# A change to a kernel

A Trainium2 kernel in raw Bass. Each change is traced through the code before it is run; then its result is given, and at the end why.

## The inputs

The reference program's inputs, by name, type and shape:

~~~text
x: float32 [32, 256, 256]
ctx_1024: float32 [32, 77, 256]
g_xattn: float32 [2]
g_ffn: float32 [2]
L0_xattn_Wq: float32 [256, 256]
L0_xattn_bq: float32 [256]
L0_xattn_Wkv: float32 [512, 256]
L0_xattn_bkv: float32 [512]
L0_xattn_Wo: float32 [256, 256]
L0_xattn_bo: float32 [256]
L0_ffn_w_freq_real: float32 [256, 256]
L0_ffn_w_freq_imag: float32 [256, 256]
L0_ffn_bias: float32 [256]
L1_xattn_wq: float32 [256, 256]
L1_xattn_wk: float32 [256, 256]
L1_xattn_wv: float32 [256, 256]
L1_xattn_wo: float32 [256, 256]
L1_xattn_rel_bias: float32 [32, 16]
L1_ffn_gate_w: float32 [8, 256]
L1_ffn_w_up: float32 [8, 512, 256]
L1_ffn_w_down: float32 [8, 256, 512]
L1_ffn_expert_bias: float32 [8]
~~~

## The kernel

This version passes the check below. Parts that the changes do not touch are left out, as marked.

~~~python
import math
from contextlib import ExitStack, contextmanager
import numpy as np
import concourse.bass as bass
from concourse import mybir
F32, F32R, BF16 = mybir.dt.float32, mybir.dt.float32r, mybir.dt.bfloat16
U32, I32 = mybir.dt.uint32, mybir.dt.int32
ALU, ACT, AX = mybir.AluOpType, mybir.ActivationFunctionType, mybir.AxisListType
P = 128
B, T, D = 32, 256, 256
S = 77
H, DH = 16, 16
G, HG = 2, 8
NC, NK = T // P, D // P
S0, S1 = 64, S - 64
NJ = HG // 2
MAIN, REST = HG * S0, HG * S1
KEYS = MAIN + REST
VW = DH + 1
GV = HG * VW
E, HID = 8, 512
NH = HID // P
TOK = B * T
PAIRS = B // 2
CAP = TOK + P
IDLE = E * CAP
NT = 2 * TOK // P + E
DEEP = 8
ROW = D + 1
EPS = 1e-5
LINE = T + S - 1
# ... lines 32 to 34 left out
    rp = np.abs(distance)
    exact = nb // 2
    ratio = np.log(np.maximum(rp, 1).astype(np.float32) / np.float32(exact))
    large = exact + (ratio / np.float32(math.log(most / exact)) * np.float32(nb - exact)).astype(np.int32)
    return (distance > 0) * nb + np.where(rp < exact, rp, np.minimum(large, nb - 1))
def constants():
    p = np.arange(P)
    ident = np.eye(P)
    head_of_dim = p[:, None] // DH == np.arange(HG)
# ... lines 44 to 51 stand in the diff
    hot[buckets(S - 1 - k), k] = 1
    a = 2 * np.pi * (np.outer(np.arange(D), np.arange(D)) % D) / D
    f = np.float32
    return {
        "c_ident": ident.astype(f), "c_head_of_dim": head_of_dim.astype(f), "c_head_of_rest": head_of_rest.astype(f),
        "c_expand": expand.astype(f), "c_before": before.astype(f), "c_hot": hot.astype(f),
        "c_cos": np.cos(a).astype(f), "c_sin": np.sin(a).astype(f),
    }
WQ0, WK0, WO0, WQ1, WK1, WO1, WF, WV0, WV1 = range(9)
WQ, WK, WO = (WQ0, WQ1), (WK0, WK1), (WO0, WO1)
def build(nc, a, out):
    acc = out
    sorted_rows = nc.dram_tensor("sorted_rows", [IDLE + P, ROW], F32, kind="Internal").ap()
    bias_line = nc.dram_tensor("bias_line", [H, LINE], F32, kind="Internal").ap()
# ... lines 66 to 68 left out
    def sbuf(ctx, name, shape, dt=F32):
        return ctx.enter_context(nc.sbuf_tensor(name, shape, dt))
    with keep:
        sems = {}
        def sem(name):
            if name not in sems:
                sems[name] = keep.enter_context(nc.semaphore(name))
            return sems[name]
        bank = [keep.enter_context(nc.psum_tensor(f"bank{i}", [P, 512], F32)) for i in range(5, 8)]
        sc = keep.enter_context(nc.psum_tensor("scores", [P, 5, 512], F32))
        bankA, bankB, bankC = bank
        ident = sbuf(keep, "ident", [P, P])
# ... lines 81 to 85 left out
        sb1 = lambda name, shape, dt=F32: sbuf(part1, name, shape, dt)
# ... lines 87 to 91 left out
        head_of_dim = sb1("head_of_dim", [P, HG])
        head_of_rest = sb1("head_of_rest", [P, HG])
        expand = sb1("expand", [P, KEYS], F32R)
        ident_b = sb1("ident_b", [P, P], BF16)
        ident_r = sb1("ident_r", [P, P], F32R)
# ... lines 97 to 105 left out
        table = sb1("table", [32, H])
        rows_each = sb1("rows_each", [P, NC])
        half_power = sb1("half_power", [P, NC])
        bias_hi = sb1("bias_hi", [P, G, NJ + 1, T], F32R)
        bias_lo = sb1("bias_lo", [P, G, NJ + 1, T], F32R)
        bias_t = sb1("bias_t", [P, NC, G, KEYS], BF16)
# ... lines 112 to 117 left out
        var = [sb1(f"var{u}", [P, NC]) for u in range(2)]
        rstd = [sb1(f"rstd{u}", [P, NC]) for u in range(2)]
        t_hi = [sb1(f"t_hi{u}", [P, NK, T], F32R) for u in range(2)]
        t_lo = [sb1(f"t_lo{u}", [P, NK, T], F32R) for u in range(2)]
        q_hi = [sb1(f"q_hi{u}", [P, G, T], F32R) for u in range(2)]
        q_lo = [sb1(f"q_lo{u}", [P, G, T], F32R) for u in range(2)]
        ctx = [sb1(f"ctx{u}", [P, NK, S]) for u in range(2)]
        c_hi = sb1("c_hi", [P, NK, 2, 2 * S0 + REST], F32R)
        c_lo = sb1("c_lo", [P, NK, 2, 2 * S0 + REST], F32R)
# ... lines 127 to 141 stand in the diff
        e1 = sb1("e1", [P, NC, E])
        score = sb1("score", [P, NC, E])
        biased = sb1("biased", [P, NC, E])
        top = sb1("top", [P, NC, E])
        top_i = sb1("top_i", [P, NC, E], U32)
        top_f = sb1("top_f", [P, NC, 2])
        hot = sb1("hot", [P, 2, NC, E])
        hot_s = sb1("hot_s", [P, 2, NC, E])
# ... lines 150 to 161 left out
        tiles_i = sb1("tiles_i", [P, E], I32)
        tiles_f = sb1("tiles_f", [P, E])
        until = sb1("until", [P, E])
        shift = sb1("shift", [P, E])
        step_of = sb1("step_of", [P, E])
        tile_no, rows_f, expert_f, past = (xn[0][:].rearrange("p c d -> p (c d)")[0:1, NT:2 * NT], xn[0][:].rearrange("p c d -> p (c d)")[0:1, 0:NT], xn[1][:].rearrange("p c d -> p (c d)")[0:1, 0:NT],
                                  xn[1][:].rearrange("p c d -> p (c d)")[0:1, NT:2 * NT])
        zero_rows = sb1("zero_rows", [P, ROW])
# ... lines 170 to 177 stand in the diff
                   (WQ1, "L1_xattn_wq"), (WK1, "L1_xattn_wk"), (WO1, "L1_xattn_wo"), (WV1, "L1_xattn_wv"))
        rflat = [r[:].rearrange("p j c d -> p (j c d)") for r in routed]
# ... lines 180 to 188 stand in the diff
        line_sb = vflat[0:H, 2600:2600 + LINE]
        bias_t_rest_f = vflat[:, 2048:2048 + NC * G * REST].rearrange("p (c g h s) -> p c g h s", c=NC, g=G, h=HG)
        bank_ht = (sc[:, 4], bankC[:])
        SMALL = 16 * 16
        TABLES = 16 * (2 + HG + 4 * NC)
        LINKS = 52
        TOKEN_BANKS = ((0, 0), (0, 1), (G, 0), (1, 0), (1, 1))
        def view(t, offset, dims, part0=0, parts=P):
            row = t[:].ap[0][0]
            return bass.AP(t, part0 * row + offset, [[row, parts], *dims])
# ... lines 199 to 206 left out
        ids = [sb2(f"ids{i}", [P, 1], U32) for i in range(DEEP)]
        xt_hi = [sb2(f"xt_hi{i}", [P, NK, P], F32R) for i in range(2)]
        xt_lo = [sb2(f"xt_lo{i}", [P, NK, P], F32R) for i in range(2)]
        relu = [sb2(f"relu{i}", [P, HID]) for i in range(2)]
        h = [sb2(f"h{i}", [P, HID]) for i in range(2)]
        ht_hi = [sb2(f"ht_hi{i}", [P, NH, P], F32R) for i in range(2)]
        ht_lo = [sb2(f"ht_lo{i}", [P, NH, P], F32R) for i in range(2)]
        y = [sb2(f"y{i}", [P, D]) for i in range(DEEP)]
# ... lines 215 to 221 stand in the diff
            return t[0] * per + (t[1] * per + more)
        def wait(engine, name, value):
            if not isinstance(value, int) or value > 0:
                engine.wait_ge(sem(name), value)
        def half(do, a, early, slots):
            def fill(slot):
                for stage, *args in slots.get(slot, ()):
                    do[stage](*args)
# ... lines 230 to 234 left out
            do["by_token"](*a, 2)
            do["join_max"](*a, 0)
            do["queries_low"](*a, 0)
            do["by_token"](*a, 3)
            do["by_token"](*a, 4)
            do["join_max"](*a, 1)
            if early:
                do["queries_low"](*a, 1)
            fill(3)
# ... lines 244 to 259 stand in the diff
            do["sums"](*a, 0, 1)
            fill(8)
            do["sums"](*a, 1, 0)
            fill(9)
            do["sums"](*a, 1, 1)
            fill(10)
        def steps(*parts):
            return {n: [step for part in parts for step in part.get(n, ())] for n in range(1, 11)}
# ... lines 268 to 282 left out
        def part1_order(do, fori):
            every = ("queries", "by_token", "join_max", "queries_low", "turn_max", "by_key", "exp", "sums", "turn", "turn_low", "output",
                     "norm", "ffn", "gate", "choose", "columns", "weights", "places", "stats0", "spread", "weigh", "send", "split_ctx", "keys", "values",
# ... lines 286 to 291 left out
            def third_half(t, more):
                n = (t[0], t[1] + 1)
                half(do, (0, t, 1), False, steps(ffn_steps(1, t), spread_steps(1, 1, t), {
                    5: [("split_ctx", 0, n), ("split_ctx", 1, n)], 7: [("keys", 0, n)]} if more else {}))
            def fourth_half(t, more):
                n = (t[0], t[1] + 1)
                extra = (spread_steps(0, 0, n), {3: [("keys", 1, n)], 5: [("values", 0, n)], 7: [("values_rest", 0, n)]},
# ... lines 299 to 308 left out
            for l in range(2):
                do["keys"](l, start)
# ... lines 311 to 341 left out
        def in_order(fori, up, x_turn, down, h_turn):
            def step(k, j, end=None):
                if end is None or j + 1 < end:
                    up(k, j + 1)
                if end is None or j + 2 < end:
# ... lines 347 to 364 left out
        def _(sp):
            small = [
                (ident[:], a["c_ident"]), (head_of_dim[:], a["c_head_of_dim"]), (head_of_rest[:], a["c_head_of_rest"]),
# ... lines 368 to 379 left out
            with nc.allow_non_contiguous_dma(reason="two small biases"):
                for dst, src in small:
                    sp.dma_start(dst, src).then_inc(sem("small_in"), 16)
            sp.dma_start(fft_in[:, 0], a["c_cos"].rearrange("(k p) n -> p k n", p=P)).then_inc(sem("fft_in"), 16)
            sp.dma_start(fft_in[:, 1], a["c_sin"].rearrange("(k p) n -> p k n", p=P)).then_inc(sem("fft_in"), 16)
            sp.dma_start(fft_in[:, 2], a["L0_ffn_w_freq_real"].rearrange("(k p) n -> p k n", p=P)).then_inc(sem("fft_in"), 16)
            sp.dma_start(fft_in[:, 3], a["L0_ffn_w_freq_imag"].rearrange("(k p) n -> p k n", p=P)).then_inc(sem("fft_in"), 16)
            for w, name in WEIGHTS:
                sp.dma_start(w_raw[w], a[name].rearrange("(k p) n -> p k n", p=P)).then_inc(sem("w_in"), 16)
# ... lines 389 to 394 left out
            for e in range(2):
                sp.dma_start(bias_f[e * S0:(e + 1) * S0],
                             bass.AP(line, e * LINE, [[1, S0], [2 * LINE, G * NJ], [1, T]])).then_inc(sem("tab_in"), 16)
            for hh in range(HG):
                sp.dma_start(bias_rest_f[hh * S1:(hh + 1) * S1],
                             bass.AP(line, hh * LINE + S0, [[1, S1], [HG * LINE, G], [1, T]])).then_inc(sem("tab_in"), 16)
            for c in range(NC):
                for g in range(G):
                    start = g * HG * LINE + c * P
                    sp.dma_start(bias_t_f[:, c, g], bass.AP(line, start, [[1, P], [LINE, HG], [1, S0]])).then_inc(sem("tab_in"), 16)
                    sp.dma_start(bias_t_rest_f[:, c, g], bass.AP(line, start + S0, [[1, P], [LINE, HG], [1, S1]])).then_inc(sem("tab_in"), 16)
# ... lines 406 to 409 left out
            def loads(t):
                for u in range(2):
                    wait(sp, f"c_hi_ready{u}", num(t, 1, 0))
                    wait(sp, f"c_lo_ready{u}", num(t, 1, 0))
                    sp.dma_start(ctx[u][:], a["ctx_t"][bass.ds(num(t, 2, u), 1), :, :]
                                 .rearrange("b (k p) s -> p (b k) s", p=P)).then_inc(sem(f"ctx_in{u}"), 16)
            def load_x(u, t):
                wait(sp, f"x_added{u}", num(t, 3, 0))
                sp.dma_start(x[u][:], a["x_rows"][bass.ds(num(t, 2 * T, u * T), T), :]
                             .rearrange("(c p) d -> p c d", p=P)).then_inc(sem(f"x_in{u}"), 16)
            def store_x(u, t):
                sp.wait_ge(sem(f"x_added{u}"), num(t, 3, 3))
                sp.dma_start(acc[bass.ds(num(t, 2 * T, u * T), T), :].rearrange("(c p) d -> p c d", p=P), x_end[:])\
# ... lines 423 to 440 left out
            def load(k, j):
# ... lines 442 to 445 left out
                row = sp.value_load(tile_table[0:1, bass.ds(k * DEEP + j, 1)], min_val=0, max_val=IDLE)
                sp.dma_start(xe[j % DEEP][:], sorted_rows[bass.ds(row, P), :]).then_inc(sem(f"xe_in{j % DEEP}"), 16)
            for j in range(DEEP):
                load(0, j)
            with sp.Fori(0, NT // DEEP - 1) as k:
                for j in range(DEEP):
                    load(k, DEEP + j)
        @block.gpsimd
        def _(pool):
            pool.memset(half_power[:], -0.5).then_inc(sem("consts"), 1)
            pool.memset(rows_each[:], float(T)).then_inc(sem("consts"), 1)
# ... lines 457 to 463 stand in the diff
                      allow_small_or_imprecise_dtypes=True).then_inc(sem("consts"), 1)
            pool.iota(run[:], pattern=[[CAP, E]], base=0, channel_multiplier=0,
                      allow_small_or_imprecise_dtypes=True).then_inc(sem("consts"), 1)
            pool.iota(token_id[:], pattern=[[P, NC]], base=0, channel_multiplier=1,
                      allow_small_or_imprecise_dtypes=True).then_inc(sem("consts"), 1)
            pool.iota(tile_table[:, 0:NT], pattern=[[1, NT]], base=0, channel_multiplier=0).then_inc(sem("consts"), 1)
            pool.iota(own_row[:], pattern=[[0, 1]], base=0, channel_multiplier=1,
                      allow_small_or_imprecise_dtypes=True).then_inc(sem("consts"), 1)
# ... lines 472 to 479 left out
            for e in range(2):
                for l in range(2):
                    for u in range(2):
                        pool.memset(view(vb, (l * 2 + u) * G * NJ * GV + e * VW + DH,
                                         [[NJ * GV, G], [GV + 2 * VW, NJ], [1, 1]], e * S0, S0), 1.0).then_inc(sem("v_ones"), 1)
                pool.wait_ge(sem("v_ones"), 4 * (e + 1))
            pool.wait_ge(sem("small_in"), SMALL)
            for l in range(2):
                for u in range(2):
                    for g in range(G):
                        pool.tensor_copy(vr[:, l, u, g, :, DH], head_of_rest[0:REST, :]).then_inc(sem("v_ones"), 1)
            def split_ctx(u, t):
                pool.wait_ge(sem(f"c_hi_ready{u}"), num(t, 1, 1))
                pool.tensor_tensor(c_lo[:, :, u, 0:2 * S0].rearrange("p k (e s) -> p k e s", e=2),
                                  ctx[u][:, :, None, 0:S0].to_broadcast([P, NK, 2, S0]),
                                  c_hi[:, :, u, 0:2 * S0].rearrange("p k (e s) -> p k e s", e=2), ALU.subtract)
                pool.tensor_tensor(c_lo[:, :, u, 2 * S0:].rearrange("p k (h s) -> p k h s", h=HG),
                                  ctx[u][:, :, None, S0:S].to_broadcast([P, NK, HG, S1]),
                                  c_hi[:, :, u, 2 * S0:].rearrange("p k (h s) -> p k h s", h=HG), ALU.subtract)\
                   .then_inc(sem(f"c_lo_ready{u}"), 1)
            def pow_var(s, u, t):
                pool.wait_ge(sem(f"var_ready{u}"), num(t, 4, s + 1))
                pool.tensor_tensor(rstd[u][:], var[u][:], half_power[:], ALU.pow).then_inc(sem(f"rstd_ready{u}"), 1)
            def norm(s, u, t):
                if s < 2:
                    pool.wait_ge(sem(f"xn_ready{u}"), num(t, 4, s + 1))
                    pool.tensor_tensor(x[u][:], x[u][:], (bo_row, ffn_row)[s][:, None, :].to_broadcast([P, NC, D]), ALU.add)\
                        .then_inc(sem(f"x_biased{u}"), 1)
            def spread(l, u, t, n):
# ... lines 509 to 521 stand in the diff
                pool.wait_ge(sem(f"hot_ready{u}"), num(t, 1, 1))
                wait(pool, f"routed_ready{u}", num(t, 1, 0))
                wait(pool, f"scattered{u}", num(t, 64, 0))
                for j in range(2):
                    last = pool.tensor_tensor(hot_s[:, j], hot[:, j], score[:], ALU.mult)
                last.then_inc(sem(f"halved{u}"), 1)
                step = 1
                for width in (4, 2):
                    pool.wait_ge(sem(f"halved{u}"), num(t, 3, step))
# ... lines 531 to 550 left out
            pool.wait_ge(sem("consts"), 12)
# ... lines 552 to 574 left out
        def _(act):
            act.wait_ge(sem("small_in"), SMALL)
            act.activation(gates[:], gates[:], ACT.Tanh).then_inc(sem("gates_ready"), 1)
            act.activation(expand[:], expand_raw, ACT.Copy).then_inc(sem("small_copied"), 1)
            act.activation(ident_r[:], ident[:], ACT.Copy).then_inc(sem("small_copied"), 1)
            act.activation(ident_b[:], ident[:], ACT.Copy).then_inc(sem("small_copied"), 1)
            act.activation(before_b[:], before_f[:], ACT.Copy).then_inc(sem("small_copied"), 1)
            act.activation(wg_hi[:], wg_raw[:], ACT.Copy).then_inc(sem("small_copied"), 1)
            act.wait_ge(sem("w_in"), 16 * len(WEIGHTS))
            act.wait_ge(sem("gates_ready"), 1)
            for w, _name in WEIGHTS:
                scale = gates[:, WO.index(w):WO.index(w) + 1] if w in WO else 1.0
                act.activation(w_hi[:, w], w_raw[w], ACT.Copy, scale=scale).then_inc(sem("w_hi_ready"), 1)
            act.wait_ge(sem("wf_sum"), 1)
            act.activation(w_hi[:, WF], wf_full, ACT.Copy).then_inc(sem("w_hi_ready"), 1)
            act.wait_ge(sem("tab_in"), TABLES)
            act.activation(bias_hi[:, :, 0:NJ, :], bias_f[:].rearrange("p (g j) t -> p g j t", g=G), ACT.Copy).then_inc(sem("bias_hi_ready"), 1)
            act.activation(bias_hi[0:REST, :, NJ, :], bias_rest_f, ACT.Copy).then_inc(sem("bias_hi_ready"), 1)
            act.activation(bias_t[:, :, :, 0:MAIN], bias_t_f.rearrange("p c g h s -> p c g (h s)"), ACT.Copy).then_inc(sem("bias_t_ready"), 1)
            act.activation(bias_t[:, :, :, MAIN:KEYS], bias_t_rest_f.rearrange("p c g h s -> p c g (h s)"), ACT.Copy).then_inc(sem("bias_t_ready"), 1)
            act.wait_ge(sem("setup_vec"), 1)
            act.activation(mark_act[:], gates[:, 0:1], ACT.Copy).then_inc(sem("setup_act"), 1)
            def split_ctx(u, t):
                act.wait_ge(sem(f"ctx_in{u}"), num(t, 16, 16))
                if u == 0:
                    wait(act, "v_done1", num(t, 2, 0))
                act.activation(c_hi[:, :, u, 0:2 * S0].rearrange("p k (e s) -> p k e s", e=2),
                               ctx[u][:, :, None, 0:S0].to_broadcast([P, NK, 2, S0]), ACT.Copy)
                act.activation(c_hi[:, :, u, 2 * S0:].rearrange("p k (h s) -> p k h s", h=HG),
                               ctx[u][:, :, None, S0:S].to_broadcast([P, NK, HG, S1]), ACT.Copy).then_inc(sem(f"c_hi_ready{u}"), 1)
            def keys(l, t):
                act.wait_ge(sem(f"k_done{l}"), num(t, 1, 1))
                for u in range(2):
                    wait(act, f"kb_ready{l}{u}", num(t, 4, 0))
                for g in range(G):
                    last = act.activation(k_hi[:, l, g].rearrange("p u s -> p (u s)"), (bankA, bankC)[l][:, g * 2 * SP:(g + 1) * 2 * SP],
                                          ACT.Identity, bias=bk[:, l, g:g + 1])
                last.then_inc(sem(f"k_hi_ready{l}"), 1)
            def turn(name, u, t, more):
                act.wait_ge(sem(f"turned{u}"), num(t, len(TURNS), TURNS.index(name) + 1))
                act.activation(t_hi[u][:].rearrange("p k t -> p (k t)"), bankC[:], ACT.Copy).then_inc(sem(f"t_hi_ready{u}"), 1)
            def queries(u, t, l):
                act.wait_ge(sem(f"q_done{u}"), num(t, 2, l + 1))
                for g in range(G):
                    act.activation(q_hi[u][:, g], bankA[:, g * T:(g + 1) * T], ACT.Identity,
# ... lines 620 to 633 stand in the diff
                        .then_inc(sem(f"exp_done{u}"), 1)
            def choose(u, t):
                act.wait_ge(sem(f"z_done{u}"), num(t, 1, 1))
                act.activation(es[u][:].rearrange("p c e -> p (c e)"), bankB[:, 0:NC * E], ACT.Exp, scale=-1.0)\
                    .then_inc(sem(f"es_ready{u}"), 1)
            def weigh(u, t):
                act.wait_ge(sem(f"weight_ready{u}"), num(t, 1, 1))
                wait(act, f"scattered{u}", num(t, 64, 0))
                for j in range(2):
                    for c in range(NC):
                        last = act.activation(routed[u][:, j, c, 0:D], xr[:, c, :], ACT.Copy, scale=weight[u][:, j, c:c + 1])
                last.then_inc(sem(f"routed_ready{u}"), 1)
            part1_order({"split_ctx": split_ctx, "keys": keys, "turn": turn, "queries": queries, "turn_max": turn_max,
                         "exp": exp, "choose": choose, "weigh": weigh}, act.Fori)
            for n in range(2 * E):
                act.wait_ge(sem(f"raw_in{n % 4}"), 16 * (n // 4 + 1))
                act.activation((up_hi, down_hi)[n % 2][:, n // 2], raw[n % 4][:], ACT.Copy).then_inc(sem("part_hi"), 1)
            def xt_part(k, j):
                act.wait_ge(sem("xe_used"), k * DEEP + (j + 1))
                act.activation(xt_hi[j % 2][:].rearrange("p k t -> p (k t)"), sc[:, j % 2, 0:D], ACT.Copy).then_inc(sem("xt_hi_ready"), 1)
            def up_part(k, j):
                act.wait_ge(sem("up_done"), k * DEEP + (j + 1))
                act.activation(relu[j % 2][:], sc[:, 2 + j % 2, :], ACT.Relu).then_inc(sem("relu_ready"), 1)
            def down_part(k, j):
# ... lines 658 to 660 left out
                act.activation(y[j % DEEP][:], (bankA, bankB)[j % 2][:, 0:D], ACT.Copy, scale=gates[:, 3:4]).then_inc(sem("y_ready"), 1)
            def ht_part(k, j):
                act.wait_ge(sem("ht_done"), k * DEEP + (j + 1))
                act.activation(ht_hi[j % 2][:].rearrange("p k t -> p (k t)"), bank_ht[j % 2], ACT.Copy).then_inc(sem("ht_hi_ready"), 1)
            in_order(act.Fori, up_part, xt_part, down_part, ht_part)
        @block.vector
        def _(dve):
# ... lines 668 to 672 left out
            dve.wait_ge(sem("fft_in"), 64)
            dve.tensor_scalar(fft_neg, fft_in[:, 3], -1.0, None, ALU.mult).then_inc(sem("fft_uv_out"), 1)
            dve.wait_ge(sem("fft_uv"), 1)
            dve.tensor_copy(fft_ut, sc[:, 0, :].rearrange("p (k n) -> p k n", k=NK)).then_inc(sem("fft_uv_out"), 1)
            dve.tensor_copy(fft_vt, sc[:, 1, :].rearrange("p (k n) -> p k n", k=NK)).then_inc(sem("fft_uv_out"), 1)
            dve.wait_ge(sem("line_done"), 1)
            dve.tensor_copy(line_sb, sc[0:H, 2, 0:LINE]).then_inc(sem("line_ready"), 1)
# ... lines 680 to 684 left out
            for n, (w, _name) in enumerate(WEIGHTS):
                dve.wait_ge(sem("w_hi_ready"), n + 1)
                scale = gates[:, WO.index(w):WO.index(w) + 1] if w in WO else 1.0
                last = dve.scalar_tensor_tensor(out=w_lo[:, w], in0=w_raw[w], scalar=scale, in1=w_hi[:, w],
# ... lines 689 to 693 left out
            dve.tensor_scalar(wf_full, sc[:, 4, :].rearrange("p (k n) -> p k n", k=NK), wf_gate[:, 0:1], None, ALU.mult)\
# ... lines 695 to 699 left out
            dve.tensor_tensor(bias_lo[:, :, 0:NJ, :], bias_f[:].rearrange("p (g j) t -> p g j t", g=G), bias_hi[:, :, 0:NJ, :], ALU.subtract)
            dve.tensor_tensor(bias_lo[0:REST, :, NJ, :], bias_rest_f, bias_hi[0:REST, :, NJ, :], ALU.subtract).then_inc(sem("bias_lo_ready"), 1)
            dve.wait_ge(sem("bias_t_ready"), 2)
            dve.wait_ge(sem("bias_lo_ready"), 1)
            dve.wait_ge(sem("consts"), 12)
            dve.tensor_copy(mark_dve[:], gates[:, 0:1]).then_inc(sem("setup_vec"), 1)
            dve.wait_ge(sem("v_ones"), 16)
            def keys(l, t):
# ... lines 708 to 713 left out
            def stats_of(s, u, t):
                rows = x_end if s == 3 else x[u]
                if s == 0:
                    dve.wait_ge(sem(f"x_in{u}"), num(t, 16, 16))
                for c in range(NC):
                    last = dve.bn_stats(stats[u][:, c], rows[:, c])
# ... lines 720 to 725 left out
            def norm(s, u, t):
                dve.wait_ge(sem(f"rstd_ready{u}"), num(t, 4, s + 1))
                if s == 3:
                    wait(dve, f"routed_ready{1 - u}", num(t, 1, u))
                rows, to = (x_end, xr) if s == 3 else (x[u], xn[u])
                for c in range(NC):
                    last = dve.tensor_scalar(to[:, c], rows[:, c], mv[u][:, c, 0:1], rstd[u][:, c:c + 1], ALU.subtract, ALU.mult)
# ... lines 733 to 737 left out
            def add_x(s, u, t):
# ... lines 739 to 741 left out
                else:
                    wait(dve, f"x_out{1 - u}", num(t, 16, 16 * u))
# ... lines 744 to 747 left out
            def values(u, t):
                dve.wait_ge(sem(f"v_done{u}"), num(t, 2, 1))
                for l in range(2):
                    for e in range(2):
                        dst = view(vb, (l * 2 + u) * G * NJ * GV + e * VW, [[NJ * GV, G], [GV + 2 * VW, NJ], [1, DH]], e * S0, S0)
                        pat = [[P, G], [2 * DH, NJ], [1, DH]]
                        src = view(bankA, l * D + e * DH, pat, e * S0, S0)
                        if l == 0:
                            last = dve.tensor_tensor(dst, src, view(bv_row, e * DH, pat, e * S0, S0), ALU.add)
                        else:
                            last = dve.tensor_copy(dst, src)
                last.then_inc(sem(f"v_ready{u}"), 1)
            def values_rest(u, t):
                dve.wait_ge(sem(f"v_done{u}"), num(t, 2, 2))
                wait(dve, f"v_ready{1 - u}", num(t, 2, 2 * u))
                link(dve.tensor_tensor(v_tmp[:], bankA[0:REST, 0:D], bv_row[0:REST, :], ALU.add), t)
                for g in range(G):
                    mask = head_of_rest[0:REST, :, None].to_broadcast([REST, HG, DH])
                    dve.tensor_tensor(vr[:, 0, u, g, :, 0:DH], v_tmp[:, g * P:(g + 1) * P].rearrange("p (h d) -> p h d", h=HG), mask, ALU.mult)
                    last = dve.tensor_tensor(vr[:, 1, u, g, :, 0:DH], bankA[0:REST, D + g * P:D + (g + 1) * P].rearrange("p (h d) -> p h d", h=HG), mask, ALU.mult)
                last.then_inc(sem(f"v_ready{u}"), 1)
            def queries_low(u, t, l, g):
                dve.wait_ge(sem(f"q_hi_ready{u}"), num(t, 2 * G, l * G + G))
                dve.scalar_tensor_tensor(
                    out=q_lo[u][:, g], in0=bankA[:, g * T:(g + 1) * T], scalar=bq[:, g:g + 1] if l == 0 else bk[:, 1, g:g + 1],
                    in1=q_hi[u][:, g], op0=ALU.add, op1=ALU.subtract).then_inc(sem(f"q_lo_ready{u}"), 1)
            def by_token(u, t, l, n):
# ... lines 775 to 789 stand in the diff
                o = sc[:, c, 0:H * VW].rearrange("p (h v) -> p h v", v=VW)
                dve.wait_ge(sem(f"pvc_done{u}"), num(t, 2 * NC, l * NC + c + 1))
                link(dve.reciprocal(rden[:, c], o[:, :, DH]), t)
                dve.tensor_tensor(xn[u][:, c].rearrange("p (h d) -> p h d", d=DH), o[:, :, 0:DH],
                                  rden[:, c, :, None].to_broadcast([P, H, DH]), ALU.mult).then_inc(sem(f"attn_ready{u}"), 1)
            def choose(u, t):
                dve.wait_ge(sem(f"es_ready{u}"), num(t, 1, 1))
                link(dve.tensor_scalar(e1[:], es[u][:], 1.0, None, ALU.add), t)
                wait(dve, f"weight_ready{1 - u}", num(t, 1, u))
# ... lines 799 to 808 left out
            def columns(u, t):
# ... lines 810 to 814 left out
                wait(dve, f"ranks_done{1 - u}", num(t, 1, u))
                dve.tensor_tensor(hot_sum[:], hot[:, 0], hot[:, 1], ALU.add).then_inc(sem(f"hot_ready{u}"), 1)
            def places(u, t):
# ... lines 818 to 828 left out
                wait(dve, f"scattered{u}", num(t, 64, 0))
# ... lines 830 to 837 left out
            part1_order({
                "keys": keys, "stats0": lambda u, t: stats_of(0, u, t), "norm": norm, "turn_low": turn_low,
# ... lines 840 to 877 left out
            def xt_part(k, j):
# ... lines 879 to 883 left out
                dve.tensor_tensor(xt_lo[j % 2][:].rearrange("p k t -> p (k t)"), sc[:, j % 2, 0:D],
                                  xt_hi[j % 2][:].rearrange("p k t -> p (k t)"), ALU.subtract).then_inc(sem("xt_lo_ready"), 1)
            def up_part(k, j):
                dve.wait_ge(sem("relu_ready"), k * DEEP + (j + 1))
                dve.scalar_tensor_tensor(out=h[j % 2][:], in0=sc[:, 2 + j % 2, :], scalar=0.0, in1=relu[j % 2][:], op0=ALU.max, op1=ALU.mult)\
# ... lines 889 to 895 left out
        def _(pe):
            def product(dst, pairs):
                for n, (w, m) in enumerate(pairs):
                    last = pe.matmul(dst, w, m, start=n == 0, stop=n == len(pairs) - 1)
                return last
            cos, sin, re, im = (fft_in[:, n] for n in range(4))
            pe.wait_ge(sem("fft_in"), 64)
            pe.wait_ge(sem("fft_uv_out"), 1)
            for m in range(NK):
                part = slice(m * P, (m + 1) * P)
                product(sc[:, 0, m * D:(m + 1) * D], [(w[:, k, part], f[:, k]) for w, f in ((re, cos), (im, sin)) for k in range(NK)])
                last = product(sc[:, 1, m * D:(m + 1) * D], [(w[:, k, part], f[:, k]) for w, f in ((re, sin), (fft_neg, cos)) for k in range(NK)])
            last.then_inc(sem("fft_uv"), 1)
            pe.wait_ge(sem("small_in"), SMALL)
            product(sc[0:H, 2, 0:LINE], [(table[:], hot_raw)]).then_inc(sem("line_done"), 1)
            pe.wait_ge(sem("fft_uv_out"), 3)
            for m in range(NK):
                part = slice(m * P, (m + 1) * P)
                last = product(sc[:, 4, m * D:(m + 1) * D], [(w[:, k, part], f[:, k]) for w, f in ((fft_ut, cos), (fft_vt, sin)) for k in range(NK)])
            last.then_inc(sem("fft_done"), 1)
            def keys(l, t):
# ... lines 917 to 919 left out
                if l == 0:
                    wait(pe, "q_lo_ready0", num(t, 2 * G, 0))
                for g in range(G):
                    part = slice(g * P, (g + 1) * P)
                    last = product((bankA, bankC)[l][:, g * 2 * SP:(g + 1) * 2 * SP],
                                   [(w[:, WK[l], k, part], m[:, k, :, S0:S0 + SP]) for k in range(NK)
                                    for w, m in passes(w_hi, w_lo, c_hi, c_lo)])
# ... lines 927 to 929 left out
            def values(u, t):
                if u == 0:
                    wait(pe, "q_lo_ready1", num(t, 2 * G, 0))
# ... lines 933 to 935 left out
                product(bankA[:], [(m[:, k, u, 0:P], w[:, WV0:WV0 + 2, k]) for k in range(NK)
                                   for m, w in passes(c_hi, c_lo, w_hi, w_lo)]).then_inc(sem(f"v_done{u}"), 1)
            def values_rest(u, t):
                pe.wait_ge(sem(f"v_ready{u}"), num(t, 2, 1))
                product(bankA[0:REST], [(m[:, k, u, P:P + REST], w[:, WV0:WV0 + 2, k]) for k in range(NK)
                                        for m, w in passes(c_hi, c_lo, w_hi, w_lo)]).then_inc(sem(f"v_done{u}"), 1)
            def turn(name, u, t, more):
# ... lines 943 to 950 left out
                rows = xr if name == "t3" else xn[u]
                for k in range(NK):
                    for c in range(NC):
                        last = pe.transpose(bankC[:, k * T + c * P:k * T + (c + 1) * P], rows[:, c, k * P:(k + 1) * P], ident[:])
# ... lines 955 to 958 left out
            def rows_by(name, u, w, t):
                turned(name, u, t)
                for c in range(NC):
                    part = slice(c * P, (c + 1) * P)
                    last = product(bankB[:, c * D:(c + 1) * D],
                                   [(m[:, k, part], n[:, w, k]) for k in range(NK) for m, n in passes(t_hi[u], t_lo[u], w_hi, w_lo)])
                last.then_inc(sem(f"o_done{u}"), 1)
            def output(l, u, t):
                if (u, l) == (0, 0):
                    wait(pe, "place_ready1", num(t, 1, 0))
# ... lines 969 to 973 left out
            def queries(u, t, l):
# ... lines 975 to 977 left out
                for g in range(G):
                    part = slice(g * P, (g + 1) * P)
                    last = product(bankA[:, g * T:(g + 1) * T],
                                   [(w[:, WQ[l], k, part], m[:, k]) for k in range(NK) for w, m in passes(w_hi, w_lo, t_hi[u], t_lo[u])])
                last.then_inc(sem(f"q_done{u}"), 1)
            def by_token(u, t, l, n):
                if n == 0:
                    pe.wait_ge(sem(f"kb_ready{l}{u}"), num(t, 4, 4))
                if n in (0, 2):
                    pe.wait_ge(sem(f"q_hi_ready{u}"), num(t, 2 * G, l * G + n // 2 + 1))
                if n < NC:
                    wait(pe, f"attn_ready{1 - u}", num(t, 2 * NC, (l + u) * NC + n + 1 - NC))
# ... lines 990 to 996 stand in the diff
                last.then_inc(sem(f"m_done{u}"), 1)
# ... lines 998 to 1018 stand in the diff
                    pe.wait_ge(sem(f"exp_done{u}"), num(t, 2 * (G + 1), (l + 1) * (G + 1)))
# ... lines 1020 to 1026 stand in the diff
                    last.then_inc(sem(f"pvc_done{u}"), 1)
            def gate(u, t):
                turned("t3", u, t)
                for c in range(NC):
                    part = slice(c * P, (c + 1) * P)
                    last = product(bankB[:, c * E:(c + 1) * E],
                                   [(m[:, k, part], n[:, k]) for k in range(NK) for m, n in passes(t_hi[u], t_lo[u], wg_hi, wg_lo)])
                last.then_inc(sem(f"z_done{u}"), 1)
            def places(u, t):
# ... lines 1036 to 1042 left out
            part1_order({
                "keys": keys, "keys_taken": keys_taken, "values": values, "values_rest": values_rest, "turn": turn, "output": output, "ffn": ffn,
                "queries": queries, "by_token": by_token, "turn_max": turn_max, "by_key": by_key, "sums": sums, "gate": gate,
# ... lines 1046 to 1051 left out
            def x_turn(k, j):
# ... lines 1053 to 1055 left out
                for n in range(NK):
                    last = pe.transpose(sc[:, j % 2, n * P:(n + 1) * P], xe[j % DEEP][:, n * P:(n + 1) * P], ident[:])
                last.then_inc(sem("xe_used"), 1)
            experts = {}
            def up(k, j):
# ... lines 1061 to 1063 left out
                product(sc[:, 2 + j % 2], [(m[:, n], w.rearrange("p e n -> p (e n)")[:, bass.ds(e * (NK * HID) + n * HID, HID)]) for n in range(NK)
                                           for m, w in passes(xt_hi[j % 2], xt_lo[j % 2], up_hi[:], up_lo[:])]).then_inc(sem("up_done"), 1)
            def h_turn(k, j):
# ... lines 1067 to 1069 left out
                for n in range(NH):
                    last = pe.transpose(bank_ht[j % 2][:, n * P:(n + 1) * P], h[j % 2][:, n * P:(n + 1) * P], ident[:])
                last.then_inc(sem("ht_done"), 1)
            def down(k, j):
# ... lines 1074 to 1078 left out
                product((bankA, bankB)[j % 2][:, 0:D], [(m[:, n], w.rearrange("p e n -> p (e n)")[:, bass.ds(e * (NH * D) + n * D, D)]) for n in range(NH)
                                                        for m, w in passes(ht_hi[j % 2], ht_lo[j % 2], down_hi[:], down_lo[:])]).then_inc(sem("down_done"), 1)
# ... lines 1081 to 1083 left out
def kernel(**inputs):
# ... lines 1085 to 1089 left out
    arrays["wq0_t"] = arrays.pop("L0_xattn_Wq").T
    arrays["wk0_t"] = kv[:D].T
    arrays["wv0_t"] = kv[D:].T
    arrays["wo0_t"] = arrays.pop("L0_xattn_Wo").T
    arrays["w_gate_t"] = arrays.pop("L1_ffn_gate_w").T
# ... lines 1095 to 1104 left out
    return result[:TOK].reshape(B, T, D)
~~~

## The check

Each version is built for the chip and then run in the instruction-level simulator with its race detector on. The run must end, and the outputs must be finite and agree with the reference within bounds. A version can fail by a data race, a semaphore race, a deadlock, NaN or inf, wrong values, a read of memory that it has not written, or a refusal by the build. The simulator fills memory that was never written with NaN and refuses most reads of bytes that still belong to an earlier tile.

## Change 1, to the kernel above

~~~diff
--- before.py
+++ after.py
@@ -44,8 +44,9 @@
     head_of_rest = p[:, None] // S1 == np.arange(HG)
     expand = np.zeros((P, KEYS))
     for h in range(HG):
-        expand[h, h * S0:(h + 1) * S0] = 1
-        expand[h, MAIN + h * S1:MAIN + (h + 1) * S1] = 1
+        row = 2 * DH * (h // 2) + h % 2
+        expand[row, h * S0:(h + 1) * S0] = 1
+        expand[row, MAIN + h * S1:MAIN + (h + 1) * S1] = 1
     before = p[:, None] < p[None, :]
     k = np.arange(LINE)
     hot = np.zeros((32, LINE))
@@ -127,15 +128,15 @@
         SP = S + 1
         k_hi = sb1("k_hi", [P, 2, G, 2, SP], F32R)
         k_lo = sb1("k_lo", [P, 2, G, 2, SP], F32R)
-        kb_hi = sb1("kb_hi", [P, 2, 2, G, KEYS], F32R)
-        kb_lo = sb1("kb_lo", [P, 2, 2, G, KEYS], F32R)
+        kb_hi = sb1("kb_hi", [P, 2, G, KEYS], F32R)
+        kb_lo = sb1("kb_lo", [P, 2, G, KEYS], F32R)
         vb = sb1("vb", [P, 2, 2, G * NJ * GV])
         vr = sb1("vr", [REST, 2, 2, G, HG, VW])
         v_tmp = sb1("v_tmp", [REST, D])
-        mx = [sb1(f"mx{u}", [P, NC, H]) for u in range(2)]
+        mx = [sb1(f"mx{u}", [P, NC, G, NJ, 2 * DH]) for u in range(2)]
         mx_rest = sb1("mx_rest", [P, NC, H])
         neg_mx = [sb1(f"neg_mx{u}", [P, G, T], F32R) for u in range(2)]
-        pr = [sb1(f"pr{u}", [P, G, NJ, T]) for u in range(2)]
+        pr = [sb1(f"pr{u}", [P, NJ, G, T]) for u in range(2)]
         pr_rest = [sb1(f"pr_rest{u}", [REST, G, T]) for u in range(2)]
         rden = sb1("rden", [P, NC, H])
         es = [sb1(f"es{u}", [P, NC, E]) for u in range(2)]
@@ -170,8 +171,8 @@
         wf_gate = sb1("wf_gate", [P, 1])
         mark_act = sb1("mark_act", [P, 1])
         mark_dve = sb1("mark_dve", [P, 1])
-        fft_in = pr[0][:].rearrange("p g j t -> p (g j t)").rearrange("p (n k d) -> p n k d", n=4, k=NK)
-        w_raw = {w: pr[1][:].rearrange("p g j t -> p (g j t)").rearrange("p (n k d) -> p n k d", n=4, k=NK)[:, n]
+        fft_in = pr[0][:].rearrange("p j g t -> p (j g t)").rearrange("p (n k d) -> p n k d", n=4, k=NK)
+        w_raw = {w: pr[1][:].rearrange("p j g t -> p (j g t)").rearrange("p (n k d) -> p n k d", n=4, k=NK)[:, n]
                  for n, w in enumerate((WQ0, WK0, WO0, WV0))}
         w_raw |= {w: t[:] for w, t in ((WQ1, x[0]), (WK1, x[1]), (WO1, xn[0]), (WV1, xn[1]))}
         WEIGHTS = ((WQ0, "wq0_t"), (WK0, "wk0_t"), (WO0, "wo0_t"), (WV0, "wv0_t"),
@@ -180,9 +181,9 @@
         fft_neg, fft_ut = (rflat[0][:, n * 512:(n + 1) * 512].rearrange("p (k d) -> p k d", k=NK) for n in range(2))
         fft_vt, wf_full = (rflat[1][:, n * 512:(n + 1) * 512].rearrange("p (k d) -> p k d", k=NK) for n in range(2))
         before_f = x_end[:, 0, 0:P]
-        bias_f = pr[0][:].rearrange("p g j t -> p (g j) t")
+        bias_f = pr[0][:].rearrange("p j g t -> p (j g) t")
         bias_rest_f = pr_rest[0][:]
-        bias_t_f = pr[1][:].rearrange("p g j t -> p (g j t)").rearrange("p (c g h s) -> p c g h s", c=NC, g=G, h=HG)
+        bias_t_f = pr[1][:].rearrange("p j g t -> p (j g t)").rearrange("p (c g h s) -> p c g h s", c=NC, g=G, h=HG)
         vflat = vb[:].rearrange("p l u n -> p (l u n)")
         expand_raw = vflat[:, 0:KEYS]
         hot_raw = vflat[0:32, 1280:1280 + LINE]
@@ -215,7 +216,7 @@
         def passes(hi_a, lo_a, hi_b, lo_b):
             return ((hi_a, hi_b), (lo_a, hi_b), (hi_a, lo_b))
         def cols(t, l, u, g, tile):
-            return t[:, l, u, g, tile * P:tile * P + (P if tile < NJ else REST)]
+            return t[:, u, g, tile * P:tile * P + (P if tile < NJ else REST)]
         def carrier(engine):
             engine.sem_inc(sem("carried"), 1)
         def num(t, per, more):
@@ -244,16 +245,15 @@
             if not early:
                 do["queries_low"](*a, 1)
             do["turn_max"](*a, 0)
+            do["turn_max"](*a, 1)
             fill(4)
-            do["by_key"](*a, 0, range(0, 2))
-            do["turn_max"](*a, 1)
-            do["by_key"](*a, 0, range(2, NJ))
+            do["by_key"](*a, 0)
+            do["by_key"](*a, 1)
             do["exp"](*a, 0)
             fill(5)
-            do["by_key"](*a, 1, range(NJ))
+            do["exp"](*a, 1)
+            do["by_key"](*a, 2)
             fill(6)
-            do["exp"](*a, 1)
-            do["by_key"](*a, 2, ())
             do["exp"](*a, 2)
             fill(7)
             do["sums"](*a, 0, 0)
@@ -457,7 +457,7 @@
             pool.memset(bk[:, 1, :], 0.0).then_inc(sem("consts"), 1)
             pool.memset(ones_b[:], 1.0).then_inc(sem("consts"), 1)
             for u in range(2):
-                pool.memset(neg_mx[u][:].bitcast(F32), 0.0).then_inc(sem("consts"), 1)
+                pool.memset(mx[u][:], 0.0).then_inc(sem("consts"), 1)
             pool.iota(iota_e[:], pattern=[[1, E]], base=0, channel_multiplier=0,
                       allow_small_or_imprecise_dtypes=True).then_inc(sem("consts"), 1)
             pool.iota(first_row[:], pattern=[[CAP, E]], base=0, channel_multiplier=0,
@@ -509,13 +509,13 @@
                 if n == 0:
                     pool.wait_ge(sem(f"k_hi_ready{l}"), num(t, 1, 1))
                     pool.wait_ge(sem(f"k_lo_ready{l}"), num(t, 1, 1))
-                    wait(pool, f"sc_done{u}", num(t, 2 * (G + 1), (l - 1) * (G + 1)))
+                    wait(pool, f"sc_done{u}", num(t, 4, l * 2))
                 to, k = ((kb_hi, k_hi), (kb_lo, k_lo))[n % 2]
                 g = n // 2
                 mask = head_of_dim[:, :, None]
-                pool.tensor_tensor(to[:, l, u, g, 0:MAIN].rearrange("p (h s) -> p h s", h=HG),
+                pool.tensor_tensor(to[:, u, g, 0:MAIN].rearrange("p (h s) -> p h s", h=HG),
                                    k[:, l, g, u, None, 0:S0].to_broadcast([P, HG, S0]), mask.to_broadcast([P, HG, S0]), ALU.mult)
-                pool.tensor_tensor(to[:, l, u, g, MAIN:KEYS].rearrange("p (h s) -> p h s", h=HG),
+                pool.tensor_tensor(to[:, u, g, MAIN:KEYS].rearrange("p (h s) -> p h s", h=HG),
                                    k[:, l, g, u, None, S0:S].to_broadcast([P, HG, S1]), mask.to_broadcast([P, HG, S1]), ALU.mult)\
                     .then_inc(sem(f"kb_ready{l}{u}"), 1)
             def weights(u, t):
@@ -620,14 +620,14 @@
                                    bias=bq[:, g:g + 1] if l == 0 else bk[:, 1, g:g + 1]).then_inc(sem(f"q_hi_ready{u}"), 1)
             def turn_max(u, t, l, g):
                 act.wait_ge(sem(f"mt_done{u}"), num(t, 2 * G, l * G + g + 1))
-                act.activation(neg_mx[u][0:HG, g], sc[0:HG, G * g, 0:T], ACT.Copy, scale=-1.0).then_inc(sem(f"neg_mx_ready{u}"), 1)
+                act.activation(neg_mx[u][:, g], sc[:, 4, g * T:(g + 1) * T], ACT.Copy, scale=-1.0).then_inc(sem(f"neg_mx_ready{u}"), 1)
             def exp(u, t, l, g):
                 scale = DH ** -0.5 if l == 0 else 1.0
                 if g == 0:
                     wait(act, f"pvc_done{u}", num(t, 2 * NC, l * NC))
-                act.wait_ge(sem(f"sc_done{u}"), num(t, 2 * (G + 1), l * (G + 1) + g + 1))
+                act.wait_ge(sem(f"sc_done{u}"), num(t, 4, l * 2 + g // G + 1))
                 if g < G:
-                    act.activation(pr[u][:, g].rearrange("p j t -> p (j t)"), sc[:, 2 * g:2 * g + 2, :].rearrange("p b n -> p (b n)"),
+                    act.activation(pr[u][:, 2 * g:2 * g + 2].rearrange("p j g t -> p (j g t)"), sc[:, 2 * g:2 * g + 2, :].rearrange("p b n -> p (b n)"),
                                    ACT.Exp, scale=scale).then_inc(sem(f"exp_done{u}"), 1)
                 else:
                     act.activation(pr_rest[u][:].rearrange("p g t -> p (g t)"), sc[0:REST, 4, :], ACT.Exp, scale=scale)\
@@ -775,15 +775,16 @@
                 dve.wait_ge(sem(f"m_done{u}"), num(t, 10, l * 5 + n + 1))
                 g, c = TOKEN_BANKS[n]
                 if g < G:
-                    dve.tensor_reduce(mx[u][:, c, g * HG:(g + 1) * HG], sc[:, NC * g + c, :].rearrange("p (h s) -> p h s", h=HG),
+                    dve.tensor_reduce(mx[u][:, c, g, :, 0:2], sc[:, NC * g + c, :].rearrange("p (i e s) -> p i e s", i=NJ, e=2),
                                       AX.X, ALU.max).then_inc(sem(f"m_read{u}"), 1)
                 else:
                     dve.tensor_reduce(mx_rest[:].rearrange("p c h -> p (c h)"), sc[:, 4, 0:NC * G * REST].rearrange("p (h s) -> p h s", s=S1),
                                       AX.X, ALU.max).then_inc(sem(f"m_read{u}"), 1)
             def join_max(u, t, l, g):
                 dve.wait_ge(sem(f"m_read{u}"), num(t, 10, l * 5 + (3, 5)[g]))
-                heads = slice(g * HG, (g + 1) * HG)
-                dve.tensor_tensor(mx[u][:, :, heads], mx[u][:, :, heads], mx_rest[:, :, heads], ALU.max).then_inc(sem(f"mx_ready{u}"), 1)
+                heads = mx[u][:, :, g, :, 0:2]
+                rest = mx_rest[:, :, g * HG:(g + 1) * HG].rearrange("p c (i e) -> p c i e", i=NJ)
+                dve.tensor_tensor(heads, heads, rest, ALU.max).then_inc(sem(f"mx_ready{u}"), 1)
             def sums(u, t, l, c, g):
                 if g == 0:
                     return
@@ -990,7 +991,7 @@
                 for g, c in (TOKEN_BANKS[n],) if n != 2 else [(g, c) for c in range(NC) for g in range(G)]:
                     b = c * G + g
                     dst, cut = (sc[:, NC * g + c], slice(0, MAIN)) if n != 2 else (sc[:, 4, b * REST:(b + 1) * REST], slice(MAIN, KEYS))
-                    pairs = [(q_hi[u][:, g, c * P:(c + 1) * P], kb_hi[:, l, u, g, cut])]
+                    pairs = [(q_hi[u][:, g, c * P:(c + 1) * P], kb_hi[:, u, g, cut])]
                     if l == 1:
                         pairs.append((ident_b[:], bias_t[:, c, g, cut]))
                     last = product(dst, pairs)
@@ -998,21 +999,33 @@
             def turn_max(u, t, l, g):
                 pe.wait_ge(sem(f"mx_ready{u}"), num(t, 2 * G, l * G + g + 1))
                 for c in range(NC):
-                    last = pe.transpose(sc[0:HG, G * g, c * P:(c + 1) * P], mx[u][:, c, g * HG:(g + 1) * HG], ident[:])
+                    last = pe.transpose(sc[:, 4, g * T + c * P:g * T + (c + 1) * P], mx[u][:, c, g].rearrange("p i r -> p (i r)"), ident[:])
                 last.then_inc(sem(f"mt_done{u}"), 1)
-            def by_key(u, t, l, g, tiles):
+            def by_key(u, t, l, g):
                 if g < G:
                     pe.wait_ge(sem(f"neg_mx_ready{u}"), num(t, 2 * G, l * G + g + 1))
                     pe.wait_ge(sem(f"q_lo_ready{u}"), num(t, 2 * G, l * G + g + 1))
-                for gg, j in [(g, j) for j in tiles] if g < G else [(n, NJ) for n in range(G)]:
-                    rows = P if j < NJ else REST
-                    dst = sc[:, 2 * gg + j // 2, (j % 2) * T:(j % 2 + 1) * T] if j < NJ else sc[0:REST, 4, gg * T:(gg + 1) * T]
-                    pairs = [(k_, q_[:, gg]) for k_, q_ in passes(cols(kb_hi, l, u, gg, j), cols(kb_lo, l, u, gg, j), q_hi[u], q_lo[u])]
-                    pairs.append((expand[:, j * P:j * P + rows], neg_mx[u][:, gg]))
-                    if l == 1:
-                        pairs += [(ident_r[0:rows, 0:rows], b_[0:rows, gg, j]) for b_ in (bias_hi, bias_lo)]
-                    last = product(dst, pairs)
-                if g == G or tiles[-1] == NJ - 1:
+                if l == 1 and g == 0:
+                    for j in range(NJ):
+                        for gg in range(G):
+                            for b_ in (bias_hi, bias_lo):
+                                pe.matmul(sc[:, j, gg * T:(gg + 1) * T], ident_r[:], b_[:, gg, j], start=gg == 0 and b_ is bias_hi, stop=False)
+                if g < G:
+                    for n in range(4):
+                        for j in range(NJ):
+                            rows, keys = slice(j * 2 * DH, (j + 1) * 2 * DH), slice(j * P, (j + 1) * P)
+                            k_, q_ = ((kb_hi[rows, u, g, keys], q_hi[u][rows, g]), (kb_lo[rows, u, g, keys], q_hi[u][rows, g]),
+                                      (kb_hi[rows, u, g, keys], q_lo[u][rows, g]), (expand[rows, keys], neg_mx[u][rows, g]))[n]
+                            last = pe.matmul(sc[:, j, g * T:(g + 1) * T], k_, q_, start=l == 0 and g == 0 and n == 0, stop=g == G - 1 and n == 3)
+                    if g == G - 1:
+                        last.then_inc(sem(f"sc_done{u}"), 1)
+                else:
+                    for gg in range(G):
+                        pairs = [(k_, q_[:, gg]) for k_, q_ in passes(cols(kb_hi, l, u, gg, NJ), cols(kb_lo, l, u, gg, NJ), q_hi[u], q_lo[u])]
+                        pairs.append((expand[:, MAIN:KEYS], neg_mx[u][:, gg]))
+                        if l == 1:
+                            pairs += [(ident_r[0:REST, 0:REST], b_[0:REST, gg, NJ]) for b_ in (bias_hi, bias_lo)]
+                        last = product(sc[0:REST, 4, gg * T:(gg + 1) * T], pairs)
                     last.then_inc(sem(f"sc_done{u}"), 1)
             def sums(u, t, l, c, g):
                 if (c, g) == (0, 0):
@@ -1020,7 +1033,7 @@
                     pe.wait_ge(sem(f"v_ready{u}"), num(t, 2, 2))
                 part = slice(c * P, (c + 1) * P)
                 first = ((l * 2 + u) * G + g) * NJ * GV
-                pairs = [(pr[u][:, g, j, part], vflat[:, first + j * GV:first + (j + 1) * GV]) for j in range(NJ)]
+                pairs = [(pr[u][:, j, g, part], vflat[:, first + j * GV:first + (j + 1) * GV]) for j in range(NJ)]
                 pairs.append((pr_rest[u][:, g, part], vr[:, l, u, g].rearrange("p h v -> p (h v)")))
                 last = product(sc[:, c, g * GV:(g + 1) * GV], pairs)
                 if g == G - 1:
~~~

### Trace

1. The hunks in order.
 - `constants`: head h of `expand` moves from row h to row 32*(h//2) + h%2.
 - Buffers: `kb_hi`/`kb_lo` lose the layer axis. `mx` becomes [P, 2, 2, 4, 32]. `pr` becomes [P, NJ, G, T].
 - `fft_in`, `w_raw`, `bias_f`, `bias_t_f`: rearrange strings renamed.
 - `cols`: drops l.
 - `half`: `turn_max` 0 and 1 run back to back, then `by_key` 0 and 1, `exp` 0, `exp` 1, `by_key` 2, `exp` 2.
 - Pool: the memset target is `mx` instead of `neg_mx`. `spread` waits on `sc_done` 4t + 2l.
 - ACT: `turn_max` reads `sc[:, 4, g*T:(g+1)*T]`. `exp` waits on two increments of `sc_done` per layer.
 - DVE: `by_token` and `join_max` write strided `mx`.
 - PE: `by_token` index; `turn_max` transposes into bank 4 of `sc`; `by_key` uses 32-row tiles into banks 0 to 3; `sums` index.

2. `expand` against `neg_mx`. The transpose of `mx[u][:, c, g].rearrange("p i r -> p (i r)")` puts head 2i+e on partition 32i+e, with the other partitions zero from the memset. Row 32*(h//2) + h%2 agrees: h=0 gives 0, h=3 gives 33, h=7 gives 97. In `by_key`, j=1 takes rows 32:64 and keys 128:256, which belong to heads 2 and 3 on rows 32 and 33. The values agree.

3. Does anyone read unwritten `mx` or `neg_mx`? Pool still makes two increments of `consts` in that loop, so the total 12 holds, and DVE executes `dve.wait_ge(sem("consts"), 12)` before its part-1 work. Slots r = 2 to 31 are written only by that memset and stay zero. ACT writes `neg_mx[u][:, g]` on all 128 partitions, so the removed memset is not missed.

4. The single `kb`. Does `spread` for layer 1 overwrite layer 0 keys still in use? `by_key` increments `sc_done{u}` once at g=1 and once at g=2, so twice per layer and four times per t. For l=0 the wait is 4t, for l=1 it is 4t+2, which covers every `by_key` of layer 0. `by_token` reads earlier on the same PE, and the Trainium skill's TensorE page says matmuls complete in program order. Could it deadlock? The third half carries `spread_steps(1, 1, t)` and the fourth `spread_steps(0, 0, n)`, each after the half that frees the buffer. The slots of the first two halves are left out.

5. `pr` layout. `exp` g=0 reads banks 0 and 1 and writes `pr[u][:, 0:2]`; bank j holds (g, t), which is the order "j g t". `sums` reads `pr[u][:, j, g, part]`. `bias_f` and `fft_in` use the same flat memory of 2048 floats. `exp` waits: g=0 and 1 give 2l+1, g=2 gives 2l+2, matching the two increments.

6. Accumulation in `by_key`. For l=0, start is true at g=0, n=0, once per bank j; that clears the bits of the whole bank. The first write for g=1 goes to columns 256:512 whose bits are clear, so it overwrites. For l=1, start falls on gg=0 with `bias_hi`; gg=1 overwrites on clear bits, then the terms add. Head masking leaves key tile j nonzero only on rows 32j:32j+32, so a contraction over 32 rows is complete.

7. Row tiles. Tile j writes bank j only: j=0 bank 0, j=3 bank 3. The four 32-row tiles therefore never share a bank, which satisfies the skill's PSUM rule that different row tiles may not access one bank at the same time. Starts 0, 32, 64 and 96 match in `k_` and `q_`. The operands stay F32R in SBUF.

8. Does `by_key` 0 overwrite banks that DVE still reads? It writes banks 2 and 3, which `by_token` reads at n=3 and 4. PE has first passed `turn_max` 1, which waits `mx_ready` at 2l+2, after `join_max` 1 and `m_read` 5. Closed by that wait.

9. Bank 4 in `turn_max`. Before the change, g=0 went to bank 0 and g=1 to bank 2. Now both groups go to bank 4, at columns 0:256 and 256:512, on all four quadrants. The first overwrite: DVE's rest reduction of bank 4 is n=2, and `join_max` 0 waits `m_read` at 5l+3, so g=0 transposes start after it.

10. The second group against ACT. First trip, u=0, t=0, l=0. PE: wait `mx_ready0` >= 1, two transposes, `mt_done0` = 1; then wait `mx_ready0` >= 2, two transposes into columns 256:512 of bank 4. ACT: wait `mt_done0` >= 1, then read `sc[:, 4, 0:256]`. Is there an edge from ACT's read to PE's second pair? PE's only wait there is `mx_ready{u}`, raised by DVE's `join_max` 1, which waits `m_read` only. Nothing on that path waits for `neg_mx_ready`; PE's first wait on that is in `by_key`, afterwards. In `half`, `join_max` 1 is issued before `turn_max` 0, so `mx_ready` may already be 2 when `mt_done` becomes 1. PE then writes bank 4 while ACT reads it.

11. Do disjoint columns rescue it? The Trainium skill's PSUM page says any two different engines on one bank and quadrant at the same time collide, whether bytes overlap or not, and that the hardware does not arbitrate. Other parts of the kernel do keep bank order: DVE `queries_low` waits `q_hi_ready` at l*G+G, so both ACT reads of bankA end first, and PE `values_rest` waits `v_ready`. The new `turn_max` has no such wait. It recurs for l=1, for u=1 and on every t.

12. Remaining places. ACT's g=1 read against `by_key` 2 in bank 4: PE passed `neg_mx_ready` 2l+2 in `by_key` 1, so that is ordered. `exp` on banks 0 to 3 while PE runs `by_key` 2 in bank 4 touches different banks. `mx` rewritten in the next layer: DVE waits `m_done`, raised after PE's transposes. SBUF falls overall, with `kb` halved and `mx` growing by 1920 bytes per buffer.

13. Weighing: the arithmetic, counts and buffer reuse close. The one open place is PE's second pair of `turn_max` transposes into bank 4 with ACT's read of the first group in the same bank, unordered from the first half onward. A PSUM bank conflict reported by the race detector is the forecast; the residual doubt is whether the detector judges by bank or by bytes.

Verdict before the run: it fails with a data race (chance of passing: 17 in 100).

### Result

The version failed with a data race.

~~~text
PsumBankConflict: PSUM bank conflict (core 0): PE WRITE(scores) and the earlier Activation READ(scores) both use PSUM bank 7, partitions 0-31, and nothing orders them: the earlier instruction is Activation instruction #32 and engine PE is only synchronized with Activation instructions through #31.
Prior Instruction I-1081 : ACT Activation wait:S[mt_done0]>=1 out=[dt.float32r@neg_mx0_set:[[512, 128], [1, 256]]] in=[dt.float32@scores_set+2048:[[2560, 128], [1, 256]], 0, -1, 0] func=ActivationFunctionType.Copy  update:S[neg_mx_ready0]++1
Current Instruction I-3076 :  PE Matmult wait:S[mx_ready0]>=2 out=[dt.float32@scores_set+2304:[[2560, 128], [1, 128]]] in=[dt.float32@ident_set:[[128, 128], [1, 128]], dt.float32@mx0_set+128:[[512, 128], [1, 128]]] start_tensor_calc=True stop_tensor_calc=True is_transpose=True tile_size=(128, 128) tile_position=(0, 0) 
~~~

## Trying a fix

Steps 10 and 11 found this fault. Activation I-1081 reads `scores` in bank 7 and raises `neg_mx_ready0`; PE I-3076 waits only for `mx_ready0` >= 2. The second pair of transposes must also wait for that first Activation read, in every layer, half and trip.

~~~diff
--- before.py
+++ after.py
@@ -999,4 +999,6 @@
             def turn_max(u, t, l, g):
                 pe.wait_ge(sem(f"mx_ready{u}"), num(t, 2 * G, l * G + g + 1))
+                if g > 0:
+                    pe.wait_ge(sem(f"neg_mx_ready{u}"), num(t, 2 * G, l * G + g))
                 for c in range(NC):
                     last = pe.transpose(sc[:, 4, g * T + c * P:g * T + (c + 1) * P], mx[u][:, c, g].rearrange("p i r -> p (i r)"), ident[:])
~~~

For g=1 the new count is 4t + 2l + 1, which Activation reaches once it has read group 0. That read needs only the first transposes, so no cycle arises. The next increment follows the second transposes and therefore the wait. Group 0 is ordered by the waits in `by_key` of the layer before. The remaining risk is a second fault hidden behind this one, in the 32-row tiles or in the left-out slots of the first two halves. Chance of passing: 77 in 100.

The patched version passed the check.

The run confirms that PE's wait on `neg_mx_ready{u}` cures the fault, and that the build and the simulator accept the rest of the change; the patched version was not run on a chip. The try's sentence on group 0 names only part of the order: the waits in `by_key` of the half before cover ACT's reads in `turn_max`, but ACT's last read of bank 4 there is `exp` 2, and PE's wait on `exp_done{u}` in `sums` puts the next half's writes to that bank after it. The patch gives up only the overlap of group 1's transposes with ACT's read of group 0, which was the fault itself. Group 1 could instead use another bank, with a matching wait in `by_key` 0.

## Why change 1 failed

The rule that decides the case is the bank rule of the Trainium skill's PSUM page: two engines need an order between them on one bank and quadrant even at disjoint columns. In the kernel before the change the groups used banks 0 and 2, and `by_key` 0, with its `neg_mx_ready` wait, stood between the two turns. A chip would likely be harmed when the two accesses overlap (not run): by that page colliding readers mostly get wrong data.

The trace in hindsight. Steps 9 to 11 decided it, and they hold. The doubt in step 13, "whether the detector judges by bank or by bytes", is settled: offsets 2048 and 2304 with 256 and 128 columns do not overlap, and it still refused. Step 4's remark on the unprinted slots of the first two halves stayed open; the patched version, which keeps the single `kb` buffers, passed the check, so the simulator met no fault there.

To carry over. When a change moves two groups' PE outputs into one PSUM bank and quadrant, look for an order, one way or the other, between the second group's write and the other engine's read of the first group; disjoint columns do not replace it.
